# Rewritten closing schedule: tails first in the last block, quarter-block top layers, one load of ids per block

A Trainium2 kernel in Tile, reviewed for correctness before it was run.

## The reference

~~~python
import numpy as np
import jax
import jax.numpy as jnp
def _softmax(x, axis=-1):
    return jax.nn.softmax(x, axis=axis)
def _gelu(x):
    return jax.nn.gelu(x, approximate=True)
def _silu(x):
    return jax.nn.silu(x)
def _sigmoid(x):
    return jax.nn.sigmoid(x)
def _layernorm(x, axis=-1, eps=1e-5):
    m = jnp.mean(x, axis=axis, keepdims=True)
    v = jnp.var(x, axis=axis, keepdims=True)
    return (x - m) / jnp.sqrt(v + eps)
def _scatter_add(tgt, idx, src, axis=0):
    return tgt.at[idx].add(src)
def _segment_sum(src, seg, n):
    return jax.ops.segment_sum(src, seg, n)
kernel_name = 'mk_rec_standalone_d1_rec_7086f9'
def setup_inputs(seed: int = 0):
    np.random.seed(seed)
    _w = jnp.asarray
    def _rec_inputs():
        import jax
        import jax.numpy as jnp
        _rk = jax.random.key(seed)
        r_batch_user = jnp.stack([jax.random.randint(jax.random.fold_in(jax.random.fold_in(_rk, 1), 0), (16384,), 18, 99999, jnp.int32), jax.random.randint(jax.random.fold_in(jax.random.fold_in(_rk, 1), 1), (16384,), 0, 99995, jnp.int32), jax.random.randint(jax.random.fold_in(jax.random.fold_in(_rk, 1), 2), (16384,), 0, 99985, jnp.int32), jax.random.randint(jax.random.fold_in(jax.random.fold_in(_rk, 1), 3), (16384,), 4, 99995, jnp.int32), jax.random.randint(jax.random.fold_in(jax.random.fold_in(_rk, 1), 4), (16384,), 6, 99990, jnp.int32), jax.random.randint(jax.random.fold_in(jax.random.fold_in(_rk, 1), 5), (16384,), 6, 100000, jnp.int32), jax.random.randint(jax.random.fold_in(jax.random.fold_in(_rk, 1), 6), (16384,), 12, 99990, jnp.int32), jax.random.randint(jax.random.fold_in(jax.random.fold_in(_rk, 1), 7), (16384,), 2, 99999, jnp.int32), jax.random.randint(jax.random.fold_in(jax.random.fold_in(_rk, 1), 8), (16384,), 1, 99986, jnp.int32), jax.random.randint(jax.random.fold_in(jax.random.fold_in(_rk, 1), 9), (16384,), 14, 99993, jnp.int32), jax.random.randint(jax.random.fold_in(jax.random.fold_in(_rk, 1), 10), (16384,), 13, 99999, jnp.int32), jax.random.randint(jax.random.fold_in(jax.random.fold_in(_rk, 1), 11), (16384,), 5, 99957, jnp.int32), jax.random.randint(jax.random.fold_in(jax.random.fold_in(_rk, 1), 12), (16384,), 1, 100001, jnp.int32), jax.random.randint(jax.random.fold_in(jax.random.fold_in(_rk, 1), 13), (16384,), 12, 99995, jnp.int32), jax.random.randint(jax.random.fold_in(jax.random.fold_in(_rk, 1), 14), (16384,), 13, 100001, jnp.int32), jax.random.randint(jax.random.fold_in(jax.random.fold_in(_rk, 1), 15), (16384,), 30, 99998, jnp.int32), jax.random.randint(jax.random.fold_in(jax.random.fold_in(_rk, 1), 16), (16384,), 18, 100001, jnp.int32), jax.random.randint(jax.random.fold_in(jax.random.fold_in(_rk, 1), 17), (16384,), 12, 100000, jnp.int32), jax.random.randint(jax.random.fold_in(jax.random.fold_in(_rk, 1), 18), (16384,), 1, 99997, jnp.int32), jax.random.randint(jax.random.fold_in(jax.random.fold_in(_rk, 1), 19), (16384,), 8, 100001, jnp.int32), jax.random.randint(jax.random.fold_in(jax.random.fold_in(_rk, 1), 20), (16384,), 12, 100000, jnp.int32), jax.random.randint(jax.random.fold_in(jax.random.fold_in(_rk, 1), 21), (16384,), 37, 99995, jnp.int32), jax.random.randint(jax.random.fold_in(jax.random.fold_in(_rk, 1), 22), (16384,), 7, 99989, jnp.int32), jax.random.randint(jax.random.fold_in(jax.random.fold_in(_rk, 1), 23), (16384,), 0, 100000, jnp.int32), jax.random.randint(jax.random.fold_in(jax.random.fold_in(_rk, 1), 24), (16384,), 9, 99998, jnp.int32), jax.random.randint(jax.random.fold_in(jax.random.fold_in(_rk, 1), 25), (16384,), 6, 99989, jnp.int32), jax.random.randint(jax.random.fold_in(jax.random.fold_in(_rk, 1), 26), (16384,), 5, 99998, jnp.int32), jax.random.randint(jax.random.fold_in(jax.random.fold_in(_rk, 1), 27), (16384,), 5, 99996, jnp.int32), jax.random.randint(jax.random.fold_in(jax.random.fold_in(_rk, 1), 28), (16384,), 6, 99984, jnp.int32), jax.random.randint(jax.random.fold_in(jax.random.fold_in(_rk, 1), 29), (16384,), 19, 99963, jnp.int32), jax.random.randint(jax.random.fold_in(jax.random.fold_in(_rk, 1), 30), (16384,), 3, 99967, jnp.int32), jax.random.randint(jax.random.fold_in(jax.random.fold_in(_rk, 1), 31), (16384,), 44, 99980, jnp.int32), jax.random.randint(jax.random.fold_in(jax.random.fold_in(_rk, 1), 32), (16384,), 6, 99998, jnp.int32), jax.random.randint(jax.random.fold_in(jax.random.fold_in(_rk, 1), 33), (16384,), 29, 99988, jnp.int32), jax.random.randint(jax.random.fold_in(jax.random.fold_in(_rk, 1), 34), (16384,), 52, 99996, jnp.int32), jax.random.randint(jax.random.fold_in(jax.random.fold_in(_rk, 1), 35), (16384,), 27, 100001, jnp.int32), jax.random.randint(jax.random.fold_in(jax.random.fold_in(_rk, 1), 36), (16384,), 0, 99997, jnp.int32), jax.random.randint(jax.random.fold_in(jax.random.fold_in(_rk, 1), 37), (16384,), 7, 99980, jnp.int32), jax.random.randint(jax.random.fold_in(jax.random.fold_in(_rk, 1), 38), (16384,), 9, 99998, jnp.int32), jax.random.randint(jax.random.fold_in(jax.random.fold_in(_rk, 1), 39), (16384,), 21, 99998, jnp.int32), jax.random.randint(jax.random.fold_in(jax.random.fold_in(_rk, 1), 40), (16384,), 0, 99994, jnp.int32), jax.random.randint(jax.random.fold_in(jax.random.fold_in(_rk, 1), 41), (16384,), 3, 99997, jnp.int32), jax.random.randint(jax.random.fold_in(jax.random.fold_in(_rk, 1), 42), (16384,), 8, 99991, jnp.int32), jax.random.randint(jax.random.fold_in(jax.random.fold_in(_rk, 1), 43), (16384,), 19, 99987, jnp.int32), jax.random.randint(jax.random.fold_in(jax.random.fold_in(_rk, 1), 44), (16384,), 20, 99994, jnp.int32), jax.random.randint(jax.random.fold_in(jax.random.fold_in(_rk, 1), 45), (16384,), 22, 99981, jnp.int32), jax.random.randint(jax.random.fold_in(jax.random.fold_in(_rk, 1), 46), (16384,), 12, 99991, jnp.int32), jax.random.randint(jax.random.fold_in(jax.random.fold_in(_rk, 1), 47), (16384,), 4, 99984, jnp.int32), jax.random.randint(jax.random.fold_in(jax.random.fold_in(_rk, 1), 48), (16384,), 20, 99995, jnp.int32), jax.random.randint(jax.random.fold_in(jax.random.fold_in(_rk, 1), 49), (16384,), 22, 100001, jnp.int32), jax.random.randint(jax.random.fold_in(jax.random.fold_in(_rk, 1), 50), (16384,), 2, 99996, jnp.int32), jax.random.randint(jax.random.fold_in(jax.random.fold_in(_rk, 1), 51), (16384,), 14, 99985, jnp.int32), jax.random.randint(jax.random.fold_in(jax.random.fold_in(_rk, 1), 52), (16384,), 4, 99996, jnp.int32), jax.random.randint(jax.random.fold_in(jax.random.fold_in(_rk, 1), 53), (16384,), 9, 99978, jnp.int32), jax.random.randint(jax.random.fold_in(jax.random.fold_in(_rk, 1), 54), (16384,), 7, 99994, jnp.int32), jax.random.randint(jax.random.fold_in(jax.random.fold_in(_rk, 1), 55), (16384,), 20, 99984, jnp.int32), jax.random.randint(jax.random.fold_in(jax.random.fold_in(_rk, 1), 56), (16384,), 23, 99994, jnp.int32), jax.random.randint(jax.random.fold_in(jax.random.fold_in(_rk, 1), 57), (16384,), 6, 99993, jnp.int32), jax.random.randint(jax.random.fold_in(jax.random.fold_in(_rk, 1), 58), (16384,), 22, 99991, jnp.int32), jax.random.randint(jax.random.fold_in(jax.random.fold_in(_rk, 1), 59), (16384,), 3, 99995, jnp.int32), jax.random.randint(jax.random.fold_in(jax.random.fold_in(_rk, 1), 60), (16384,), 9, 99988, jnp.int32), jax.random.randint(jax.random.fold_in(jax.random.fold_in(_rk, 1), 61), (16384,), 4, 99991, jnp.int32), jax.random.randint(jax.random.fold_in(jax.random.fold_in(_rk, 1), 62), (16384,), 13, 99992, jnp.int32), jax.random.randint(jax.random.fold_in(jax.random.fold_in(_rk, 1), 63), (16384,), 17, 99981, jnp.int32), jax.random.randint(jax.random.fold_in(jax.random.fold_in(_rk, 1), 64), (16384,), 5, 99997, jnp.int32), jax.random.randint(jax.random.fold_in(jax.random.fold_in(_rk, 1), 65), (16384,), 12, 99990, jnp.int32), jax.random.randint(jax.random.fold_in(jax.random.fold_in(_rk, 1), 66), (16384,), 46, 99984, jnp.int32), jax.random.randint(jax.random.fold_in(jax.random.fold_in(_rk, 1), 67), (16384,), 9, 99960, jnp.int32), jax.random.randint(jax.random.fold_in(jax.random.fold_in(_rk, 1), 68), (16384,), 26, 99988, jnp.int32)], axis=1)
        r_batch_label = jax.random.randint(jax.random.fold_in(_rk, 2), (16384, 1), 1, 99989, jnp.int32)
        return r_batch_user, r_batch_label
    r_batch_user, r_batch_label = _rec_inputs()
    def _L0_rec_setup():
        import jax, jax.numpy as jnp
        import numpy as np
        ITEM_NUM = 100000
        E = 96
        FG = [20, 20, 10, 10, 2, 2, 2, 1, 1, 1]
        F = sum(FG)
        G = len(FG)
        B = 8192
        EPS_DICE = 1e-09
        EPS_BN = 1e-05
        def _bn_eval(x, eps):
            return x * (1.0 / np.sqrt(1.0 + eps))
        def _dice(x, alpha, eps):
            p = jax.nn.sigmoid(_bn_eval(x, eps))
            return (alpha * (1.0 - p) + p) * x
        def _forward(batch_user, batch_label, emb, W1, b1, a1, W2, b2, W3, b3, Wf1, bf1, af1, Wf2, bf2, af2, Wf3, bf3, window):
            u = emb[batch_user]
            ql = emb[batch_label[:, 0]]
            q = jnp.broadcast_to(ql[:, None, :], u.shape)
            z = jnp.concatenate([q, u, q - u, q * u], axis=-1)
            h = _dice(z @ W1 + b1, a1, EPS_DICE)
            h = h @ W2 + b2
            att = h @ W3 + b3
            eff = (batch_user < ITEM_NUM)[..., None]
            pre = jnp.where(eff, u * att, 0.0)
            pooled = jnp.einsum('gf,bfe->bge', window, pre).reshape(u.shape[0], G * E)
            x = jnp.concatenate([pooled, ql], axis=-1)
            h = _dice(_bn_eval(x @ Wf1 + bf1, EPS_BN), af1, EPS_DICE)
            h = _dice(_bn_eval(h @ Wf2 + bf2, EPS_BN), af2, EPS_DICE)
            return h @ Wf3 + bf3
        key = jax.random.key(seed)
        k = jax.random.split(key, 16)
        def xav(kk, shape):
            return jax.random.normal(kk, shape, jnp.float32) * np.sqrt(2.0 / (shape[0] + shape[1]))
        emb = jax.random.normal(k[0], (ITEM_NUM + 1, E), jnp.float32) * 0.0001
        W1 = xav(k[1], (4 * E, 64))
        b1 = jnp.zeros((64,), jnp.float32)
        a1 = jax.random.uniform(k[2], (64,), jnp.float32)
        W2 = xav(k[3], (64, 16))
        b2 = jnp.zeros((16,), jnp.float32)
        W3 = xav(k[4], (16, 1))
        b3 = jnp.zeros((1,), jnp.float32)
        Wf1 = xav(k[5], ((G + 1) * E, 200))
        bf1 = jnp.zeros((200,), jnp.float32)
        af1 = jax.random.uniform(k[6], (200,), jnp.float32)
        Wf2 = xav(k[7], (200, 80))
        bf2 = jnp.zeros((80,), jnp.float32)
        af2 = jax.random.uniform(k[8], (80,), jnp.float32)
        Wf3 = xav(k[9], (80, 1))
        bf3 = jnp.zeros((1,), jnp.float32)
        wm = np.zeros((G, F), np.float32)
        s = 0
        for i, f in enumerate(FG):
            wm[i, s:s + f] = 1.0
            s += f
        window = jnp.asarray(wm)
        batch_user = jax.random.randint(k[10], (B, F), 0, ITEM_NUM + 1)
        batch_label = jax.random.randint(k[11], (B, 1), 0, ITEM_NUM)
        return dict(batch_user=batch_user, batch_label=batch_label, emb=emb, W1=W1, b1=b1, a1=a1, W2=W2, b2=b2, W3=W3, b3=b3, Wf1=Wf1, bf1=bf1, af1=af1, Wf2=Wf2, bf2=bf2, af2=af2, Wf3=Wf3, bf3=bf3, window=window)
    _L0_rec_all = _L0_rec_setup()
    _L0_rec_in = {k: v for k, v in _L0_rec_all.items() if k in ('emb', 'W1', 'b1', 'a1', 'W2', 'b2', 'W3', 'b3', 'Wf1', 'bf1', 'af1', 'Wf2', 'bf2', 'af2', 'Wf3', 'bf3', 'window', )}
    del _L0_rec_all
    return {
        "r_batch_user": r_batch_user,
        "r_batch_label": r_batch_label,
        "L0_rec_emb": _L0_rec_in["emb"],
        "L0_rec_W1": _L0_rec_in["W1"],
        "L0_rec_b1": _L0_rec_in["b1"],
        "L0_rec_a1": _L0_rec_in["a1"],
        "L0_rec_W2": _L0_rec_in["W2"],
        "L0_rec_b2": _L0_rec_in["b2"],
        "L0_rec_W3": _L0_rec_in["W3"],
        "L0_rec_b3": _L0_rec_in["b3"],
        "L0_rec_Wf1": _L0_rec_in["Wf1"],
        "L0_rec_bf1": _L0_rec_in["bf1"],
        "L0_rec_af1": _L0_rec_in["af1"],
        "L0_rec_Wf2": _L0_rec_in["Wf2"],
        "L0_rec_bf2": _L0_rec_in["bf2"],
        "L0_rec_af2": _L0_rec_in["af2"],
        "L0_rec_Wf3": _L0_rec_in["Wf3"],
        "L0_rec_bf3": _L0_rec_in["bf3"],
        "L0_rec_window": _L0_rec_in["window"],
    }
def reference(r_batch_user, r_batch_label, L0_rec_emb, L0_rec_W1, L0_rec_b1, L0_rec_a1, L0_rec_W2, L0_rec_b2, L0_rec_W3, L0_rec_b3, L0_rec_Wf1, L0_rec_bf1, L0_rec_af1, L0_rec_Wf2, L0_rec_bf2, L0_rec_af2, L0_rec_Wf3, L0_rec_bf3, L0_rec_window):
    import jax
    import jax.numpy as jnp
    def _L0_rec_ref(batch_user, batch_label, emb, W1, b1, a1, W2, b2, W3, b3, Wf1, bf1, af1, Wf2, bf2, af2, Wf3, bf3, window):
        import jax, jax.numpy as jnp
        import numpy as np
        ITEM_NUM = 100000
        E = 96
        FG = [20, 20, 10, 10, 2, 2, 2, 1, 1, 1]
        F = sum(FG)
        G = len(FG)
        B = 8192
        EPS_DICE = 1e-09
        EPS_BN = 1e-05
        def _bn_eval(x, eps):
            return x * (1.0 / np.sqrt(1.0 + eps))
        def _dice(x, alpha, eps):
            p = jax.nn.sigmoid(_bn_eval(x, eps))
            return (alpha * (1.0 - p) + p) * x
        def _forward(batch_user, batch_label, emb, W1, b1, a1, W2, b2, W3, b3, Wf1, bf1, af1, Wf2, bf2, af2, Wf3, bf3, window):
            u = emb[batch_user]
            ql = emb[batch_label[:, 0]]
            q = jnp.broadcast_to(ql[:, None, :], u.shape)
            z = jnp.concatenate([q, u, q - u, q * u], axis=-1)
            h = _dice(z @ W1 + b1, a1, EPS_DICE)
            h = h @ W2 + b2
            att = h @ W3 + b3
            eff = (batch_user < ITEM_NUM)[..., None]
            pre = jnp.where(eff, u * att, 0.0)
            pooled = jnp.einsum('gf,bfe->bge', window, pre).reshape(u.shape[0], G * E)
            x = jnp.concatenate([pooled, ql], axis=-1)
            h = _dice(_bn_eval(x @ Wf1 + bf1, EPS_BN), af1, EPS_DICE)
            h = _dice(_bn_eval(h @ Wf2 + bf2, EPS_BN), af2, EPS_DICE)
            return h @ Wf3 + bf3
        return _forward(batch_user, batch_label, emb, W1, b1, a1, W2, b2, W3, b3, Wf1, bf1, af1, Wf2, bf2, af2, Wf3, bf3, window)
    y = _L0_rec_ref(r_batch_user, r_batch_label, L0_rec_emb, L0_rec_W1, L0_rec_b1, L0_rec_a1, L0_rec_W2, L0_rec_b2, L0_rec_W3, L0_rec_b3, L0_rec_Wf1, L0_rec_bf1, L0_rec_af1, L0_rec_Wf2, L0_rec_bf2, L0_rec_af2, L0_rec_Wf3, L0_rec_bf3, L0_rec_window)
    return y
~~~

## The kernel before

This version passed the check below.

~~~python
from contextlib import ExitStack
import numpy as np
import concourse.bass as bass
import concourse.tile as tile
from concourse import mybir
from concourse._compat import with_exitstack
from concourse.masks import make_identity
F32 = mybir.dt.float32
I32 = mybir.dt.int32
AF = mybir.ActivationFunctionType
ALU = mybir.AluOpType
PSUM = bass.MemoryType.PSUM
P = 128
B, F, E, G = 16384, 69, 96, 10
ITEM_NUM = 100000
H1, H2 = 64, 16
D1, D2 = 200, 80
DH = D1 // 2
BLK = 512
NBLK = B // BLK
FM = 64
NTAIL = F - FM
NS = BLK // FM
NMAIN = BLK // NS
NCH = NMAIN + NTAIL
NQ = BLK // P
NT = NCH * 4
NCOL = NT + NQ
NPAIR = NBLK * NCH // 2
S_DICE = float(1.0 / np.sqrt(1.0 + 1e-9))
S_BN = float(1.0 / np.sqrt(1.0 + 1e-5))
POOL_LAG = 8
EARLY = 3 * NMAIN // 4
class Pack:
    def __init__(self, **shapes):
        self.places, self.width = {}, 0
        for name, (row, n, m) in shapes.items():
            self.places[name] = slice(row, row + n), slice(self.width, self.width + m)
            self.width += m
    def of(self, tile, name):
        p, c = self.places[name]
        return tile[p, c]
    def fill(self, **values):
        t = np.zeros((P, self.width), np.float32)
        for name, v in values.items():
            p, c = self.places[name]
            t[p, c] = v
        return t
NEAR = Pack(
    W1=(0, E, 4 * H1),
    b1=(E, 1, H1),
    a1=(0, P, 1),
    W2T=(0, H2, 2 * H1),
    W3=(0, H2, 1),
    b2=(0, H2, 1),
    b3=(0, P, 1),
    wtile=(0, P, 2 * G),
)
FAR = Pack(
    wrow=(0, E, NTAIL * G),
    Wf1=(0, E, (G + 1) * D1),
    Wf2=(0, DH, 2 * D2),
    Wf3=(0, D2, 1),
    bf1=(0, DH, 2),
    af1=(0, DH, 2),
    bf2=(0, D2, 1),
    af2=(0, D2, 1),
    bf3=(0, P, 1),
)
@with_exitstack
def rec_kernel(
    ctx: ExitStack,
    tc: tile.TileContext,
    idx: bass.AP,
    emb: bass.AP,
    rows: bass.AP,
    near: bass.AP,
    far: bass.AP,
    out: bass.AP,
):
    nc = tc.nc
    const = ctx.enter_context(tc.tile_pool(name="const", bufs=1))
    ipool = ctx.enter_context(tc.tile_pool(name="ipool", bufs=2))
    upool = ctx.enter_context(tc.tile_pool(name="upool", bufs=14))
    tpool = ctx.enter_context(tc.tile_pool(name="tpool", bufs=5))
    hpool = ctx.enter_context(tc.tile_pool(name="hpool", bufs=3))
    ypool = ctx.enter_context(tc.tile_pool(name="ypool", bufs=8))
    rpool = ctx.enter_context(tc.tile_pool(name="rpool", bufs=2))
    bpool = ctx.enter_context(tc.tile_pool(name="bpool", bufs=2))
    xpool = ctx.enter_context(tc.tile_pool(name="xpool", bufs=1))
    def by_field(ap):
        return ap.rearrange("e (s o) -> e s o", o=1).to_broadcast([ap.shape[0], NS, FM])
    def load_ids(n):
        t = ipool.tile([P, 2, NCOL], I32, tag="ids", name=f"ids{n}")
        nc.sync.dma_start(out=t.rearrange("p b n -> p (b n)"), in_=idx[n // 2])
        return {n: t[:, 0, :], n + 1: t[:, 1, :]}
    ids = load_ids(0)
    wn = const.tile([P, NEAR.width], F32, name="wn")
    nc.sync.dma_start(out=wn, in_=near)
    wf = const.tile([P, FAR.width], F32, name="wf")
    nc.scalar.dma_start(out=wf, in_=far)
    ident = const.tile([P, P], F32, name="ident")
    make_identity(nc, ident)
    w1 = NEAR.of(wn, "W1").rearrange("e (k h) -> e k h", h=H1)
    Cq = const.tile([E + 1, H1], F32, name="Cq")
    nc.vector.tensor_add(Cq[0:E, :], w1[:, 0, :], w1[:, 2, :])
    nc.vector.tensor_copy(Cq[E : E + 1], NEAR.of(wn, "b1"))
    Wp = w1[:, 3, :]
    As = [const.tile([P, NMAIN // 4, H1], F32, name=f"A{i}") for i in range(2)]
    nc.vector.tensor_sub(As[0][0:E, 0, :], w1[:, 1, :], w1[:, 2, :])
    nc.vector.tensor_copy(As[0][0:E, 1:, :], As[0][0:E, 0:1, :].to_broadcast([E, NMAIN // 4 - 1, H1]))
    nc.vector.tensor_copy(As[1][0:E], As[0][0:E])
    A = As[0][0:E, 0, :]
    uTs = [[const.tile([P, 512], F32, name=f"uT{v}_{i}") for i in range(3)] for v in range(4)]
    def ones():
        for i in range(3):
            for v in range(4):
                nc.vector.tensor_copy(
                    uTs[v][i][E:P, :].rearrange("e (s f) -> e s f", f=FM),
                    by_field(ident[E:P, E + v * NS : E + (v + 1) * NS]),
                )
    qTs = []
    for i in range(2):
        t = const.tile([E + 1, BLK], F32, name=f"qT{i}")
        nc.vector.memset(t[E : E + 1, :], 1.0)
        qTs.append(t)
    a1c = NEAR.of(wn, "a1")
    na1c = const.tile([P, 1], F32, name="na1c")
    nc.vector.tensor_scalar(na1c, a1c, -1.0, 1.0, ALU.mult, ALU.add)
    w3 = NEAR.of(wn, "W3")
    w3b = const.tile([H2, E], F32, name="w3b")
    nc.vector.tensor_copy(w3b, w3.to_broadcast([H2, E]))
    b2m = const.tile([H2, P], F32, name="b2m")
    nc.vector.tensor_copy(b2m, NEAR.of(wn, "b2").to_broadcast([H2, P]))
    v2 = const.tile([P, 32], F32, name="v2")
    nc.vector.memset(v2, 0.0)
    vrep = const.tile([P, E], F32, name="vrep")
    bb = const.tile([P, 1], F32, name="bb")
    R = NEAR.of(wn, "wtile")
    wr = FAR.of(wf, "wrow").rearrange("e (f g) -> e f g", g=G)
    wf1 = FAR.of(wf, "Wf1").rearrange("e (k n) -> e k n", n=D1)
    wf2 = FAR.of(wf, "Wf2").rearrange("e (k n) -> e k n", n=D2)
    wf3 = FAR.of(wf, "Wf3")
    bf1c = [FAR.of(wf, "bf1")[:, i : i + 1] for i in range(2)]
    af1c = [FAR.of(wf, "af1")[:, i : i + 1] for i in range(2)]
    bf2c = FAR.of(wf, "bf2")
    af2c = FAR.of(wf, "af2")
    bf3c = FAR.of(wf, "bf3")
    res = const.tile([P, NBLK * NQ], F32, name="res")
    def dice_weights(b, a, name):
        sb, sa, sna = (const.tile(list(b.shape), F32, name=f"{name}_{k}") for k in range(3))
        nc.vector.tensor_scalar_mul(sb, b, S_BN * S_DICE)
        nc.vector.tensor_scalar_mul(sa, a, S_BN)
        nc.vector.tensor_scalar(sna, a, -S_BN, S_BN, ALU.mult, ALU.add)
        return sb, sa, sna
    dice1 = [dice_weights(b, a, f"dice1_{i}") for i, (b, a) in enumerate(zip(bf1c, af1c))]
    dice2 = dice_weights(bf2c, af2c, "dice2")
    with tc.tile_pool(name="prep_ps", bufs=1, space=PSUM) as pps:
        pv = pps.tile([P, E], F32, name="pv")
        nc.tensor.matmul(pv, NEAR.of(wn, "W2T"), w3b, start=True, stop=True)
        nc.vector.tensor_copy(vrep, pv)
        for i in range(2):
            nc.vector.tensor_copy(v2[i * H1 : (i + 1) * H1, i : i + 1], pv[i * H1 : (i + 1) * H1, 0:1])
        pb = pps.tile([P, 1], F32, name="pb")
        nc.tensor.matmul(pb, b2m, w3, start=True, stop=True)
        nc.vector.tensor_add(bb, pb, NEAR.of(wn, "b3"))
    ps_tr = ctx.enter_context(tc.tile_pool(name="ps_tr", bufs=2, space=PSUM))
    ps_h = ctx.enter_context(tc.tile_pool(name="ps_h", bufs=2, space=PSUM))
    ps_x = ctx.enter_context(tc.tile_pool(name="ps_x", bufs=2, space=PSUM))
    ps_acc = ctx.enter_context(tc.tile_pool(name="ps_acc", bufs=1, space=PSUM))
    ps_m = ctx.enter_context(tc.tile_pool(name="ps_m", bufs=1, space=PSUM))
    V = const.tile([E, NTAIL, D1], F32, name="V")
    def tail_weights(f):
        nc.vector.tensor_scalar_mul(V[:, f, :], wf1[:, 0, :], wr[:, f, 0:1])
        for g in range(1, G):
            nc.vector.scalar_tensor_tensor(
                V[:, f, :], wf1[:, g, :], wr[:, f, g : g + 1], V[:, f, :], ALU.mult, ALU.add
            )
    def gather(table, dst, index):
        nc.gpsimd.indirect_dma_start(
            out=dst,
            out_offset=None,
            in_=table,
            in_offset=bass.IndirectOffsetOnAxis(ap=index, axis=0),
        )
    def chunk(c):
        n, k = divmod(c, NCH)
        if n == NBLK - 1 and k >= EARLY:
            k = NMAIN + k - EARLY if k < EARLY + NTAIL else k - NTAIL
        return n, k
    def head_gather(n):
        q = bpool.tile([P, NQ, E], F32, tag="q", name=f"q{n}")
        for k in range(NQ):
            gather(emb, q[:, k, :], ids[n][:, NT + k : NT + k + 1])
        return q
    def head_turn(n, q):
        pq = ps_x.tile([E, BLK], F32, tag="x", name=f"pq{n}")
        for k in range(NQ):
            nc.tensor.transpose(pq[:, k * P : (k + 1) * P], q[:, k, :], ident)
        nc.vector.tensor_copy(qTs[n % 2][0:E, 0:BLK], pq)
    def head_rows(n):
        for h in range(2):
            pc = ps_x.tile([P, NMAIN // 8, H1], F32, tag="x", name=f"pc{n}_{h}")
            for k in range(NMAIN // 8):
                x = (h * NMAIN // 8 + k) * 4 * NS
                nc.tensor.matmul(pc[E:P, k, :], qTs[n % 2][:, x : x + 4 * NS], Cq, start=True, stop=True)
            nc.scalar.copy(As[n % 2][E:P, h * NMAIN // 8 : (h + 1) * NMAIN // 8, :], pc[E:P])
    turns = [0] * 4
    def room(k):
        v = k % 4 if k < NMAIN else turns.index(min(turns))
        turns[v] += 1
        return uTs[v][turns[v] % len(uTs[v])]
    def fetch(i):
        u = upool.tile([P, 8, E], F32, tag="u", name=f"u{i}")
        uT = []
        quT = tpool.tile([E, 2, 512], F32, tag="quT", name=f"quT{i}")
        for j in range(2):
            n, k = chunk(2 * i + j)
            ptr = ps_tr.tile([E, 512], F32, tag="tr", name=f"ptr{i}_{j}")
            for t in range(4):
                gather(rows, u[:, 4 * j + t, :], ids[n][:, 4 * k + t : 4 * k + t + 1])
                nc.tensor.transpose(ptr[:, t * P : (t + 1) * P], u[:, 4 * j + t, :], ident)
            q = qTs[n % 2][0:E]
            if k < NMAIN:
                nc.vector.tensor_tensor(
                    quT[:, j, :].rearrange("e (s f) -> e s f", f=FM),
                    ptr.rearrange("e (s f) -> e s f", f=FM),
                    by_field(q[:, k * NS : (k + 1) * NS]),
                    ALU.mult,
                )
            else:
                nc.vector.tensor_tensor(quT[:, j, :], ptr, q[:, 0:BLK], ALU.mult)
            uT.append(room(k))
            nc.scalar.copy(uT[j][0:E], ptr)
        return u, uT, quT
    def hidden(i, uT, quT):
        ph = ps_h.tile([P, 512], F32, tag="h", name=f"ph{i}")
        places = [chunk(2 * i + j) for j in range(2)]
        sums = [ph[j * H1 : (j + 1) * H1, :] for j in range(2)]
        for (n, k), p in zip(places, sums):
            if k >= NMAIN:
                nc.tensor.matmul(p, Cq, qTs[n % 2], start=True, stop=False)
        for j, ((n, k), p) in enumerate(zip(places, sums)):
            if k < NMAIN:
                nc.tensor.matmul(p, As[n % 2][:, k // 4, :], uT[j], start=True, stop=False)
            else:
                nc.tensor.matmul(p, A, uT[j][0:E], start=False, stop=False)
        for j, p in enumerate(sums):
            nc.tensor.matmul(p, Wp, quT[:, j, :], start=False, stop=True)
        y = ypool.tile([P, 512], F32, tag="y", name=f"y{i}")
        nc.scalar.activation(y, ph, AF.Sigmoid, scale=S_DICE)
        nc.scalar.activation(y, y, AF.Identity, bias=a1c, scale=na1c)
        nc.vector.tensor_mul(y, ph, y)
        return y
    def attend_rows(b, ys):
        pr = ps_x.tile([P, 512], F32, tag="x", name=f"prow{b}")
        for k, y in enumerate(ys):
            nc.tensor.matmul(pr[32 * k : 32 * (k + 1), :], v2, y, start=True, stop=True)
        row = rpool.tile([P, 512], F32, tag="row", name=f"row{b}")
        nc.scalar.copy(row, pr)
        return row
    def attend_tail(i, j, y, uT):
        n, k = chunk(2 * i + j)
        pa = ps_x.tile([E, 512], F32, tag="x", name=f"pa{i}_{j}")
        nc.tensor.matmul(pa, vrep[j * H1 : (j + 1) * H1, :], y[j * H1 : (j + 1) * H1, :], start=True, stop=True)
        nc.vector.scalar_tensor_tensor(pres[n][:, k - NMAIN, :], pa, bb[0:E], uT[j][0:E], ALU.add, ALU.mult)
    def spread(b, row):
        pt = ps_x.tile([P, 4, 4, 32], F32, tag="x", name=f"patt{b}")
        for t in range(4):
            nc.tensor.transpose(pt[:, t].rearrange("p k j -> p (k j)"), row[:, t * P : (t + 1) * P], ident)
        rw = rpool.tile([P, 16, 2, 2 * G], F32, tag="rw", name=f"rw{b}")
        for j in range(2):
            nc.vector.scalar_tensor_tensor(
                rw[:, :, j, :],
                pt.rearrange("p t k j -> p (t k) j")[:, :, j : j + 1].to_broadcast([P, 16, 2 * G]),
                bb,
                R.rearrange("p (o g) -> p o g", o=1).to_broadcast([P, 16, 2 * G]),
                ALU.add,
                ALU.mult,
            )
        return rw
    def pool(i, u, rw):
        todo = [(j, *chunk(2 * i + j)) for j in range(2)]
        todo = [(j, n, k) for j, n, k in todo if k < NMAIN]
        if not todo:
            return
        pa = ps_acc.tile([E, 2, NS, G], F32, tag="acc", name=f"acc{i}")
        for j, n, k in todo:
            for t in range(4):
                nc.tensor.matmul(
                    pa[:, j, 2 * t : 2 * t + 2, :].rearrange("e n g -> e (n g)"),
                    u[:, 4 * j + t, :],
                    rw[:, 4 * t + i % 4, j, :],
                    start=True,
                    stop=True,
                )
        if len(todo) == 2:
            _, n, k = todo[0]
            nc.vector.tensor_copy(
                pooled[n][:, :, k * NS : (k + 2) * NS].rearrange("e g s -> e s g"),
                pa.rearrange("e j s g -> e (j s) g"),
            )
        else:
            j, n, k = todo[0]
            nc.vector.tensor_copy(
                pooled[n][:, :, k * NS : (k + 1) * NS].rearrange("e g s -> e s g"), pa[:, j]
            )
    def dice(x, g, p, b, weights):
        sb, sa, sna = weights
        nc.scalar.activation(g, p, AF.Sigmoid, bias=sb, scale=S_BN * S_DICE)
        nc.scalar.activation(g, g, AF.Identity, bias=sa, scale=sna)
        nc.vector.scalar_tensor_tensor(x, p, b, g, ALU.add, ALU.mult)
    KTOP = G + 1 + NTAIL
    def top1(n, cols, h, part, p1):
        if part == 0:
            p1 = ps_m.tile([DH, BLK], F32, tag="m", name=f"p1_{n}_{h}_{cols.start}")[:, cols]
        for k in range(part * KTOP // 4, (part + 1) * KTOP // 4):
            if k <= G:
                w, x = wf1[:, k], pooled[n][:, k, cols] if k < G else qTs[n % 2][0:E, cols]
            else:
                w, x = V[:, k - G - 1], pres[n][:, k - G - 1, cols]
            nc.tensor.matmul(p1, w[:, h * DH : (h + 1) * DH], x, start=(k == 0), stop=(k == KTOP - 1))
        if part < 3:
            return p1
        g1 = xpool.tile([DH, BLK], F32, tag="g1", name=f"g1_{n}_{h}_{cols.start}")[:, cols]
        dice(x1s[n][:, h, cols], g1, p1, bf1c[h], dice1[h])
    def top2(n, cols):
        x2 = xpool.tile([D2, BLK], F32, tag="x2", name=f"x2_{n}_{cols.start}")[:, cols]
        g2 = xpool.tile([DH, BLK], F32, tag="g1", name=f"g2_{n}_{cols.start}")[0:D2, cols]
        p2 = ps_m.tile([D2, BLK], F32, tag="m", name=f"p2_{n}_{cols.start}")[:, cols]
        for i in range(2):
            nc.tensor.matmul(p2, wf2[:, i, :], x1s[n][:, i, cols], start=(i == 0), stop=(i == 1))
        dice(x2, g2, p2, bf2c, dice2)
        return x2
    def top3(n, cols, x2):
        k0, k1 = cols.start // P, cols.stop // P
        p3 = ps_m.tile([P, k1 - k0], F32, tag="m", name=f"p3_{n}_{cols.start}")
        for k in range(k1 - k0):
            nc.tensor.matmul(p3[:, k : k + 1], x2[:, k * P : (k + 1) * P], wf3, start=True, stop=True)
        nc.vector.tensor_scalar(res[:, n * NQ + k0 : n * NQ + k1], p3, bf3c, None, ALU.add)
    def store():
        p4 = ps_m.tile([NBLK * NQ, P], F32, tag="m", name="p4")
        nc.tensor.transpose(p4, res, ident)
        r = xpool.tile([NBLK * NQ, P], F32, tag="g1", name="r")
        nc.vector.tensor_copy(r, p4)
        nc.sync.dma_start(out=out.rearrange("(m p) o -> m (p o)", p=P), in_=r)
    pooled, pres, x1s, x2s, qs, us, hs, ys, bands, rws, p1s = ({} for _ in range(11))
    def top_steps(n, cols):
        def half(h, part):
            if n not in x1s:
                x1s[n] = xpool.tile([DH, 2, BLK], F32, tag="x1", name=f"x1_{n}")
            p1s[n] = top1(n, cols, h, part, p1s.get(n))
        steps = [lambda h=h, part=part: half(h, part) for h in range(2) for part in range(4)]
        steps.append(lambda: x2s.__setitem__(n, top2(n, cols)))
        steps.append(lambda: top3(n, cols, x2s.pop(n)))
        return steps
    plan = {}
    def at(step, work):
        plan.setdefault(step, []).append(work)
    for n in range(NBLK):
        first, end = n * NCH // 2, ((n + 1) * NCH - 1) // 2
        if n > 0:
            if n % 2 == 0:
                at(first - 24, lambda n=n: ids.update(load_ids(n)))
            at(first - 14, lambda n=n: qs.__setitem__(n, head_gather(n)))
            at(first - 11, lambda n=n: head_turn(n, qs.pop(n)))
            at(first - 9, lambda n=n: head_rows(n))
        if n < NBLK - 1:
            for s, work in enumerate(top_steps(n, slice(0, BLK))):
                at(end + POOL_LAG + 4 + s, work)
        else:
            for s, work in enumerate(top_steps(n, slice(0, BLK // 2))):
                at(NPAIR - 7 + s, work)
            for s, work in enumerate(top_steps(n, slice(BLK // 2, BLK))):
                at(end + POOL_LAG + 1 + s, work)
    for f in range(NTAIL):
        at(2 + 2 * f, lambda f=f: tail_weights(f))
    with tc.manual_schedule():
        qs[0] = head_gather(0)
        head_turn(0, qs.pop(0))
        head_rows(0)
        ones()
        for i in range(NPAIR + POOL_LAG + 16):
            if 0 <= i - POOL_LAG < NPAIR and i - POOL_LAG in us:
                k = i - POOL_LAG
                pool(k, us.pop(k), rws[k // 4])
            if 0 <= i - 3 < NPAIR and (i - 3) % 4 == 3:
                b = (i - 3) // 4
                bands[b] = attend_rows(b, [ys[4 * b + k] for k in range(4)])
            if 0 <= i - 3 < NPAIR:
                k = i - 3
                uT = hs.pop(k)[0]
                for j in range(2):
                    if chunk(2 * k + j)[1] >= NMAIN:
                        attend_tail(k, j, ys[k], uT)
            if 0 <= i - 4 < NPAIR and (i - 4) % 4 == 3:
                b = (i - 4) // 4
                rws[b] = spread(b, bands.pop(b))
                for k in range(4):
                    ys.pop(4 * b + k)
            if 0 <= i - 2 < NPAIR:
                ys[i - 2] = hidden(i - 2, *hs[i - 2])
            if i == NPAIR - 1:
                for k in range(i - 7, i - 3):
                    pool(k, us.pop(k), rws[k // 4])
            if i < NPAIR:
                for j in range(2):
                    n, k = chunk(2 * i + j)
                    if n not in pooled:
                        pooled[n] = bpool.tile([E, G, BLK], F32, tag="pooled", name=f"pooled{n}")
                        pres[n] = xpool.tile([E, NTAIL, BLK], F32, tag="pre", name=f"pre{n}")
                u, uT, quT = fetch(i)
                us[i], hs[i] = u, (uT, quT)
            for work in plan.pop(i, []):
                work()
        store()
    assert not plan
def kernel(**inputs):
    import concourse.bacc as bacc
    from concourse.bass_utils import run_bass_kernel_spmd
    x = {k.removeprefix("L0_rec_").removeprefix("r_"): np.asarray(v) for k, v in inputs.items()}
    user = x["batch_user"].reshape(NBLK, BLK, F)
    main = user[:, :, :FM].reshape(NBLK, NMAIN * 4, P).transpose(0, 2, 1)
    tail = user[:, :, FM:].reshape(NBLK, NQ, P, NTAIL).transpose(0, 2, 3, 1).reshape(NBLK, P, NTAIL * NQ)
    labels = x["batch_label"].reshape(NBLK, NQ, P).transpose(0, 2, 1)
    window = x["window"]
    wtile = np.zeros((2, FM, 2, G), np.float32)
    for n in range(2):
        wtile[n, :, n, :] = window[:, :FM].T
    ids = np.concatenate([main, tail, labels], axis=2)
    def side_by_side(a, n):
        return a.reshape(n, -1, a.shape[1]).transpose(1, 0, 2).reshape(-1, n * a.shape[1])
    arrays = {
        "idx": ids.reshape(NBLK // 2, 2, P, NCOL).transpose(0, 2, 1, 3).reshape(NBLK // 2, P, 2 * NCOL),
        "emb": x["emb"],
        "rows": np.concatenate([x["emb"][:ITEM_NUM], np.zeros((1, E), np.float32)], axis=0),
        "near": NEAR.fill(
            W1=side_by_side(x["W1"], 4),
            b1=x["b1"],
            a1=np.tile(x["a1"], 2)[:, None],
            W2T=np.tile(x["W2"].T, 2),
            W3=x["W3"],
            b2=x["b2"][:, None],
            b3=x["b3"],
            wtile=wtile.reshape(P, 2 * G),
        ),
        "far": FAR.fill(
            wrow=window[:, FM:].T.reshape(-1),
            Wf1=side_by_side(x["Wf1"], G + 1),
            Wf2=side_by_side(x["Wf2"], 2),
            Wf3=x["Wf3"],
            bf1=x["bf1"].reshape(2, DH).T,
            af1=x["af1"].reshape(2, DH).T,
            bf2=x["bf2"][:, None],
            af2=x["af2"][:, None],
            bf3=x["bf3"],
        ),
    }
    arrays = {f"in_{k}": np.ascontiguousarray(v) for k, v in arrays.items()}
    nc = bacc.Bacc("TRN2", target_bir_lowering=False, num_devices=1)
    args = [
        nc.dram_tensor(k, v.shape, mybir.dt.from_np(v.dtype), kind="ExternalInput").ap() for k, v in arrays.items()
    ]
    out = nc.dram_tensor("out_0", (B, 1), F32, kind="ExternalOutput").ap()
    with tile.TileContext(nc) as tc:
        rec_kernel(tc, *args, out)
    r = run_bass_kernel_spmd(nc, [arrays], core_ids=[0])
    return r.results[0]["out_0"]
~~~

## The change

The change shortens the end of the kernel. The last block handles its five tail fields first, and its top layers run in quarters of 128 samples. The last eight pairs get a hand-written order with shorter lags and two-pair attention bands. The first 127 output rows are stored together while the last quarter finishes and stores its own 128 values, and ids are now loaded one block at a time.

~~~diff
--- before.py
+++ after.py
@@ -29,9 +29,9 @@
 NPAIR = NBLK * NCH // 2
 S_DICE = float(1.0 / np.sqrt(1.0 + 1e-9))
 S_BN = float(1.0 / np.sqrt(1.0 + 1e-5))
 POOL_LAG = 8
-EARLY = 3 * NMAIN // 4
+CLOSE = 8
 class Pack:
     def __init__(self, **shapes):
         self.places, self.width = {}, 0
         for name, (row, n, m) in shapes.items():
@@ -90,12 +90,12 @@
     xpool = ctx.enter_context(tc.tile_pool(name="xpool", bufs=1))
     def by_field(ap):
         return ap.rearrange("e (s o) -> e s o", o=1).to_broadcast([ap.shape[0], NS, FM])
     def load_ids(n):
-        t = ipool.tile([P, 2, NCOL], I32, tag="ids", name=f"ids{n}")
-        nc.sync.dma_start(out=t.rearrange("p b n -> p (b n)"), in_=idx[n // 2])
-        return {n: t[:, 0, :], n + 1: t[:, 1, :]}
-    ids = load_ids(0)
+        t = ipool.tile([P, NCOL], I32, tag="ids", name=f"ids{n}")
+        nc.sync.dma_start(out=t, in_=idx[n])
+        return t
+    ids = {0: load_ids(0)}
     wn = const.tile([P, NEAR.width], F32, name="wn")
     nc.sync.dma_start(out=wn, in_=near)
     wf = const.tile([P, FAR.width], F32, name="wf")
     nc.scalar.dma_start(out=wf, in_=far)
@@ -184,10 +184,10 @@
             in_offset=bass.IndirectOffsetOnAxis(ap=index, axis=0),
         )
     def chunk(c):
         n, k = divmod(c, NCH)
-        if n == NBLK - 1 and k >= EARLY:
-            k = NMAIN + k - EARLY if k < EARLY + NTAIL else k - NTAIL
+        if n == NBLK - 1:
+            k = (k - NTAIL) % NCH
         return n, k
     def head_gather(n):
         q = bpool.tile([P, NQ, E], F32, tag="q", name=f"q{n}")
         for k in range(NQ):
@@ -209,13 +209,15 @@
     def room(k):
         v = k % 4 if k < NMAIN else turns.index(min(turns))
         turns[v] += 1
         return uTs[v][turns[v] % len(uTs[v])]
-    def fetch(i):
+    def fetch(i, between=None):
         u = upool.tile([P, 8, E], F32, tag="u", name=f"u{i}")
         uT = []
         quT = tpool.tile([E, 2, 512], F32, tag="quT", name=f"quT{i}")
         for j in range(2):
+            if j == 1 and between:
+                between()
             n, k = chunk(2 * i + j)
             ptr = ps_tr.tile([E, 512], F32, tag="tr", name=f"ptr{i}_{j}")
             for t in range(4):
                 gather(rows, u[:, 4 * j + t, :], ids[n][:, 4 * k + t : 4 * k + t + 1])
@@ -251,36 +253,42 @@
         nc.scalar.activation(y, ph, AF.Sigmoid, scale=S_DICE)
         nc.scalar.activation(y, y, AF.Identity, bias=a1c, scale=na1c)
         nc.vector.tensor_mul(y, ph, y)
         return y
-    def attend_rows(b, ys):
-        pr = ps_x.tile([P, 512], F32, tag="x", name=f"prow{b}")
-        for k, y in enumerate(ys):
-            nc.tensor.matmul(pr[32 * k : 32 * (k + 1), :], v2, y, start=True, stop=True)
-        row = rpool.tile([P, 512], F32, tag="row", name=f"row{b}")
+    def attend_rows(b, n):
+        pr = ps_x.tile([P, 512], F32, tag="x", name=f"prow{b}")[0 : 32 * n]
+        for k in range(n):
+            nc.tensor.matmul(pr[32 * k : 32 * (k + 1), :], v2, ys[b + k], start=True, stop=True)
+        row = rpool.tile([P, 512], F32, tag="row", name=f"row{b}")[0 : 32 * n]
         nc.scalar.copy(row, pr)
-        return row
+        bands[b] = row
     def attend_tail(i, j, y, uT):
         n, k = chunk(2 * i + j)
         pa = ps_x.tile([E, 512], F32, tag="x", name=f"pa{i}_{j}")
         nc.tensor.matmul(pa, vrep[j * H1 : (j + 1) * H1, :], y[j * H1 : (j + 1) * H1, :], start=True, stop=True)
         nc.vector.scalar_tensor_tensor(pres[n][:, k - NMAIN, :], pa, bb[0:E], uT[j][0:E], ALU.add, ALU.mult)
-    def spread(b, row):
-        pt = ps_x.tile([P, 4, 4, 32], F32, tag="x", name=f"patt{b}")
+    def spread(b, n):
+        row = bands.pop(b)
+        pt = ps_x.tile([P, 4, n, 32], F32, tag="x", name=f"patt{b}")
         for t in range(4):
-            nc.tensor.transpose(pt[:, t].rearrange("p k j -> p (k j)"), row[:, t * P : (t + 1) * P], ident)
-        rw = rpool.tile([P, 16, 2, 2 * G], F32, tag="rw", name=f"rw{b}")
+            nc.tensor.transpose(
+                pt[:, t].rearrange("p k j -> p (k j)"), row[:, t * P : (t + 1) * P], ident[0 : 32 * n, 0 : 32 * n]
+            )
+        rw = rpool.tile([P, 16, 2, 2 * G], F32, tag="rw", name=f"rw{b}")[:, 0 : 4 * n]
         for j in range(2):
             nc.vector.scalar_tensor_tensor(
                 rw[:, :, j, :],
-                pt.rearrange("p t k j -> p (t k) j")[:, :, j : j + 1].to_broadcast([P, 16, 2 * G]),
+                pt.rearrange("p t k j -> p (t k) j")[:, :, j : j + 1].to_broadcast([P, 4 * n, 2 * G]),
                 bb,
-                R.rearrange("p (o g) -> p o g", o=1).to_broadcast([P, 16, 2 * G]),
+                R.rearrange("p (o g) -> p o g", o=1).to_broadcast([P, 4 * n, 2 * G]),
                 ALU.add,
                 ALU.mult,
             )
-        return rw
-    def pool(i, u, rw):
+        for k in range(n):
+            rws[b + k] = rw[:, k::n]
+            ys.pop(b + k)
+    def pool(i):
+        u, rw = us.pop(i), rws.pop(i)
         todo = [(j, *chunk(2 * i + j)) for j in range(2)]
         todo = [(j, n, k) for j, n, k in todo if k < NMAIN]
         if not todo:
             return
@@ -289,9 +297,9 @@
             for t in range(4):
                 nc.tensor.matmul(
                     pa[:, j, 2 * t : 2 * t + 2, :].rearrange("e n g -> e (n g)"),
                     u[:, 4 * j + t, :],
-                    rw[:, 4 * t + i % 4, j, :],
+                    rw[:, t, j, :],
                     start=True,
                     stop=True,
                 )
         if len(todo) == 2:
@@ -314,12 +322,14 @@
     def top1(n, cols, h, part, p1):
         if part == 0:
             p1 = ps_m.tile([DH, BLK], F32, tag="m", name=f"p1_{n}_{h}_{cols.start}")[:, cols]
         for k in range(part * KTOP // 4, (part + 1) * KTOP // 4):
-            if k <= G:
-                w, x = wf1[:, k], pooled[n][:, k, cols] if k < G else qTs[n % 2][0:E, cols]
+            if k < NTAIL:
+                w, x = V[:, k], pres[n][:, k, cols]
+            elif k == NTAIL:
+                w, x = wf1[:, G], qTs[n % 2][0:E, cols]
             else:
-                w, x = V[:, k - G - 1], pres[n][:, k - G - 1, cols]
+                w, x = wf1[:, k - NTAIL - 1], pooled[n][:, k - NTAIL - 1, cols]
             nc.tensor.matmul(p1, w[:, h * DH : (h + 1) * DH], x, start=(k == 0), stop=(k == KTOP - 1))
         if part < 3:
             return p1
         g1 = xpool.tile([DH, BLK], F32, tag="g1", name=f"g1_{n}_{h}_{cols.start}")[:, cols]
@@ -337,84 +347,113 @@
         p3 = ps_m.tile([P, k1 - k0], F32, tag="m", name=f"p3_{n}_{cols.start}")
         for k in range(k1 - k0):
             nc.tensor.matmul(p3[:, k : k + 1], x2[:, k * P : (k + 1) * P], wf3, start=True, stop=True)
         nc.vector.tensor_scalar(res[:, n * NQ + k0 : n * NQ + k1], p3, bf3c, None, ALU.add)
-    def store():
-        p4 = ps_m.tile([NBLK * NQ, P], F32, tag="m", name="p4")
-        nc.tensor.transpose(p4, res, ident)
-        r = xpool.tile([NBLK * NQ, P], F32, tag="g1", name="r")
+    def store(n):
+        p4 = ps_m.tile([n, P], F32, tag="m", name="p4")
+        nc.tensor.transpose(p4, res[:, 0:n], ident)
+        r = xpool.tile([n, P], F32, tag="g1", name="r")
         nc.vector.tensor_copy(r, p4)
-        nc.sync.dma_start(out=out.rearrange("(m p) o -> m (p o)", p=P), in_=r)
+        nc.sync.dma_start(out=out[0 : n * P].rearrange("(m p) o -> m (p o)", p=P), in_=r)
+    def top3_last(x2):
+        p3 = ps_m.tile([1, P], F32, tag="m", name="p3_last")
+        nc.tensor.matmul(p3, wf3, x2, start=True, stop=True)
+        r = xpool.tile([1, P], F32, tag="r1", name="r1")
+        nc.vector.tensor_scalar(r, p3, bf3c[0:1], None, ALU.add)
+        nc.sync.dma_start(out=out[B - P :].rearrange("p o -> o p"), in_=r)
     pooled, pres, x1s, x2s, qs, us, hs, ys, bands, rws, p1s = ({} for _ in range(11))
     def top_steps(n, cols):
         def half(h, part):
             if n not in x1s:
                 x1s[n] = xpool.tile([DH, 2, BLK], F32, tag="x1", name=f"x1_{n}")
             p1s[n] = top1(n, cols, h, part, p1s.get(n))
         steps = [lambda h=h, part=part: half(h, part) for h in range(2) for part in range(4)]
         steps.append(lambda: x2s.__setitem__(n, top2(n, cols)))
-        steps.append(lambda: top3(n, cols, x2s.pop(n)))
+        if n * BLK + cols.stop < B:
+            steps.append(lambda: top3(n, cols, x2s.pop(n)))
+        else:
+            steps.append(lambda: top3_last(x2s.pop(n)))
         return steps
+    def rows_of(b, n):
+        return lambda: attend_rows(b, n)
+    def spread_of(b, n):
+        return lambda: spread(b, n)
+    def pool_of(k):
+        return lambda: pool(k)
+    def hidden_of(k):
+        return lambda: ys.__setitem__(k, hidden(k, *hs[k]))
+    def tails_of(k):
+        def work():
+            uT = hs.pop(k)[0]
+            for j in range(2):
+                if chunk(2 * k + j)[1] >= NMAIN:
+                    attend_tail(k, j, ys[k], uT)
+        return work
+    def fetch_of(k, between=()):
+        def work():
+            for j in range(2):
+                n = chunk(2 * k + j)[0]
+                if n not in pooled:
+                    pooled[n] = bpool.tile([E, G, BLK], F32, tag="pooled", name=f"pooled{n}")
+                    pres[n] = xpool.tile([E, NTAIL, BLK], F32, tag=f"pre{n == NBLK - 1}", name=f"pre{n}")
+            u, uT, quT = fetch(k, lambda: [w() for w in between])
+            us[k], hs[k] = u, (uT, quT)
+        return work
     plan = {}
-    def at(step, work):
-        plan.setdefault(step, []).append(work)
+    def at(step, *work):
+        plan.setdefault(step, []).extend(work)
+    close = NPAIR - CLOSE
+    for i in range(close):
+        if i >= POOL_LAG:
+            at(i, pool_of(i - POOL_LAG))
+        if i >= 3 and (i - 3) % 4 == 3:
+            at(i, rows_of(i - 6, 4))
+        if i >= 3:
+            at(i, tails_of(i - 3))
+        if i >= 4 and (i - 4) % 4 == 3:
+            at(i, spread_of(i - 7, 4))
+        if i >= 2:
+            at(i, hidden_of(i - 2))
+        at(i, fetch_of(i))
+    c = close
+    at(c, pool_of(c - 8), pool_of(c - 7), tails_of(c - 3), hidden_of(c - 2), fetch_of(c))
+    at(c + 1, pool_of(c - 6), pool_of(c - 5), tails_of(c - 2), hidden_of(c - 1), fetch_of(c + 1))
+    at(c + 2, rows_of(c - 4, 4), tails_of(c - 1), hidden_of(c), spread_of(c - 4, 4), pool_of(c - 4), fetch_of(c + 2))
+    at(c + 3, pool_of(c - 3), pool_of(c - 2), hidden_of(c + 1), fetch_of(c + 3, [hidden_of(c + 2)]))
+    at(c + 4, pool_of(c - 1), fetch_of(c + 4, [hidden_of(c + 3)]))
+    at(c + 5, rows_of(c, 4), spread_of(c, 4), pool_of(c), fetch_of(c + 5, [hidden_of(c + 4)]))
+    at(c + 6, pool_of(c + 1), pool_of(c + 2), fetch_of(c + 6, [hidden_of(c + 5)]))
+    at(c + 7, pool_of(c + 3), rows_of(c + 4, 2), fetch_of(c + 7, [spread_of(c + 4, 2), hidden_of(c + 6)]))
     for n in range(NBLK):
         first, end = n * NCH // 2, ((n + 1) * NCH - 1) // 2
         if n > 0:
-            if n % 2 == 0:
-                at(first - 24, lambda n=n: ids.update(load_ids(n)))
+            at(first - 20, lambda n=n: ids.__setitem__(n, load_ids(n)))
             at(first - 14, lambda n=n: qs.__setitem__(n, head_gather(n)))
             at(first - 11, lambda n=n: head_turn(n, qs.pop(n)))
             at(first - 9, lambda n=n: head_rows(n))
         if n < NBLK - 1:
             for s, work in enumerate(top_steps(n, slice(0, BLK))):
                 at(end + POOL_LAG + 4 + s, work)
-        else:
-            for s, work in enumerate(top_steps(n, slice(0, BLK // 2))):
-                at(NPAIR - 7 + s, work)
-            for s, work in enumerate(top_steps(n, slice(BLK // 2, BLK))):
-                at(end + POOL_LAG + 1 + s, work)
     for f in range(NTAIL):
         at(2 + 2 * f, lambda f=f: tail_weights(f))
+    quarter = [top_steps(NBLK - 1, slice(r * P, (r + 1) * P)) for r in range(NQ)]
+    for s in range(10):
+        at(c - 4 + s // 3, quarter[0][s])
+        at(c + s // 3, quarter[1][s])
+    d = NPAIR
+    at(d, pool_of(c + 4), hidden_of(c + 7), pool_of(c + 5), *quarter[2][0:4], rows_of(c + 6, 2), *quarter[2][4:8])
+    at(d, spread_of(c + 6, 2), quarter[2][8], *quarter[3][0:1])
+    at(d, pool_of(c + 6), pool_of(c + 7))
+    at(d, quarter[2][9], lambda: store(B // P - 1))
+    at(d, *quarter[3][1:])
     with tc.manual_schedule():
         qs[0] = head_gather(0)
         head_turn(0, qs.pop(0))
         head_rows(0)
         ones()
-        for i in range(NPAIR + POOL_LAG + 16):
-            if 0 <= i - POOL_LAG < NPAIR and i - POOL_LAG in us:
-                k = i - POOL_LAG
-                pool(k, us.pop(k), rws[k // 4])
-            if 0 <= i - 3 < NPAIR and (i - 3) % 4 == 3:
-                b = (i - 3) // 4
-                bands[b] = attend_rows(b, [ys[4 * b + k] for k in range(4)])
-            if 0 <= i - 3 < NPAIR:
-                k = i - 3
-                uT = hs.pop(k)[0]
-                for j in range(2):
-                    if chunk(2 * k + j)[1] >= NMAIN:
-                        attend_tail(k, j, ys[k], uT)
-            if 0 <= i - 4 < NPAIR and (i - 4) % 4 == 3:
-                b = (i - 4) // 4
-                rws[b] = spread(b, bands.pop(b))
-                for k in range(4):
-                    ys.pop(4 * b + k)
-            if 0 <= i - 2 < NPAIR:
-                ys[i - 2] = hidden(i - 2, *hs[i - 2])
-            if i == NPAIR - 1:
-                for k in range(i - 7, i - 3):
-                    pool(k, us.pop(k), rws[k // 4])
-            if i < NPAIR:
-                for j in range(2):
-                    n, k = chunk(2 * i + j)
-                    if n not in pooled:
-                        pooled[n] = bpool.tile([E, G, BLK], F32, tag="pooled", name=f"pooled{n}")
-                        pres[n] = xpool.tile([E, NTAIL, BLK], F32, tag="pre", name=f"pre{n}")
-                u, uT, quT = fetch(i)
-                us[i], hs[i] = u, (uT, quT)
+        for i in range(NPAIR + 1):
             for work in plan.pop(i, []):
                 work()
-        store()
     assert not plan
 def kernel(**inputs):
     import concourse.bacc as bacc
     from concourse.bass_utils import run_bass_kernel_spmd
@@ -430,9 +469,9 @@
     ids = np.concatenate([main, tail, labels], axis=2)
     def side_by_side(a, n):
         return a.reshape(n, -1, a.shape[1]).transpose(1, 0, 2).reshape(-1, n * a.shape[1])
     arrays = {
-        "idx": ids.reshape(NBLK // 2, 2, P, NCOL).transpose(0, 2, 1, 3).reshape(NBLK // 2, P, 2 * NCOL),
+        "idx": ids,
         "emb": x["emb"],
         "rows": np.concatenate([x["emb"][:ITEM_NUM], np.zeros((1, E), np.float32)], axis=0),
         "near": NEAR.fill(
             W1=side_by_side(x["W1"], 4),
~~~

## The check

The check is the build for the chip, then a run in the instruction-level simulator with its race detector on. The run must end, and the outputs must be finite and agree with the reference within bounds. The ways it can end:

A. it passes
B. a data race: two accesses to the same memory (SBUF, PSUM or DRAM) that nothing orders, a PSUM bank conflict among them
C. a semaphore race: a wait that different increments can meet, or an increment or clear that is not ordered with a wait and can change what the wait sees
D. deadlock or hang: instructions wait on each other for ever, whether the build finds the cycle, the simulator stops, or the run times out
E. NaN or inf turns up in an output or on the way
F. wrong values: finite, but they differ from the reference by more than the check allows
G. a read of memory that was never written or still holds another tile's data, or an access out of bounds
H. the build refuses the kernel: no space, an operand or instruction that the hardware rules do not allow, or a check of the builder such as low-precision accumulation
I. the chip stops the program with an error

## The review, before the run

**SBUF space, the place that deserves the least trust.** `tag=f"pre{n == NBLK - 1}"` splits one tag into `preFalse` and `preTrue` in a pool with `bufs=1`. Each is 5·512·4 = 10240 bytes per partition. The split is needed, because the last block writes its tails (pairs 1069–1071) before block 30's top layers read theirs (within steps 1081–1086). Both tiles are therefore live at once.

Bytes per partition, rounded up to 32:
- `const` holds about 55488: `wf` 9696, `As` 8192, `uTs` 24576, `qT` 4096, `V` 4000, `wn` 1888 and small tiles.
- `ipool` holds 2·1120 = 2240, down from 4480.
- `upool` holds 14·3072 = 43008, `tpool` 5·4096 = 20480 and `ypool` 8·2048 = 16384.
- `rpool` holds 4096 + 5120 = 9216.
- `bpool` holds 3072 + 2·20480 = 44032.
- `xpool` holds 20480 + 4096 + 2048 + 2048 + 512 (`r1`) = 29184, up from 18432.

The total is about 220032. The earlier version needed about 211520. The Trainium skill's SBUF page gives 224 KiB active on trn2, less 16 KiB of DMA descriptor scratch, which leaves about 208 KiB. The earlier version fits with some 1.5 KB to spare. This one is over by some 7 KB, since halving `ids` returns only 2240 of the 10752 bytes added. No pool's `bufs` was lowered.

**PSUM slot order in `ps_m` (`bufs=1`).** This is a second serious doubt. At step `d`, `*quarter[3][0:1]` writes four matmuls into a new `p1` of tag `m`. That tile stays open until part 3, in `quarter[3][1:]`. Between the two come `quarter[2][9]`, whose `top3` takes tag `m` for `p3`, and `store`, which takes it for `p4`. The only slot is held by a `p1` whose last reader comes later. If `manual_schedule` keeps TensorE in code order, no order satisfies this and the build should report a deadlock over slots. It resolves only if the later parts of `p1` may move ahead of `p3`. Space is the more basic check and should be refused first.

**Other PSUM use.** Tags tr 2, h 2, x 2, acc 1 and m 1 still make eight banks. Block 30's top layers (1081–1090), `quarter[0]` (1092–1095) and `quarter[1]` (1096–1099) do not overlap in `m`.

**Closing order, safe.** With c = 1096:
- `hidden_of` covers every pair once, and bands c−4, c, c+4 and c+6 have all their `ys` before `rows_of`.
- `pool_of` runs for every pair after its `spread`.
- `rw` slots are free when needed: the pools of `rw(c)` end at step c+7, and `spread(c+6, 2)` comes at `d`.
- `upool`, `tpool` and `ypool` reuse stays within their counts.

**Last block, safe.** `k = (k - NTAIL) % NCH` gives tails 64–68 and then mains 0–63, with both main chunks of a pair in one block. Quarter r reads the pooled columns of chunks 16r to 16r+15, and those pools precede it. `quarter[3][0]` reads only `pres` 0–3, so it may precede the last pools.

**Ids, safe.** `ids` of block n replaces block n−2 at `first - 20`, after its last gather. `head_gather` at `first - 14` follows the load. The host layout `[NBLK, P, NCOL]` matches `idx[n]`.

**Shapes and unwritten data, safe.**
- A two-pair band copies only rows 0–63 and transposes with `ident[0:64, 0:64]`.
- `rw[:, k::n]` yields four entries, which matches `rw[:, t, j, :]`.
- `store(127)` reads only the 127 written columns of `res`.
- `top3_last` produces `[1, 128]` from `wf3` and `x2`, and writes rows disjoint from the first store.

**Numerics, safe.** `top1` only permutes the 16 fp32 accumulations. Its start and stop flags still fall on k = 0 and k = 15.

**Races and semaphores, safe.** All waits are generated from tile accesses, and the kernel adds none by hand.

Chances: A 10%, B 1%, C 1%, D 25%, E 1%, F 2%, G 2%, H 57%, I 1%.

Forecast: H

## The result

The version was refused by the build.

~~~text
ValueError: Not enough space for pool "xpool" with 28.5 kb per partition, max_allocated=0 in MemoryType.SB. There was 21.46875 kb per partition left
  Pool allocated at kernel.py:90
  line 505, in kernel: rec_kernel(tc, *args, out)
~~~

## The repair

A later version passed the same check. Against the failing version:

~~~diff
--- before.py
+++ after.py
@@ -82,9 +82,9 @@
     const = ctx.enter_context(tc.tile_pool(name="const", bufs=1))
     ipool = ctx.enter_context(tc.tile_pool(name="ipool", bufs=2))
     upool = ctx.enter_context(tc.tile_pool(name="upool", bufs=14))
-    tpool = ctx.enter_context(tc.tile_pool(name="tpool", bufs=5))
+    tpool = ctx.enter_context(tc.tile_pool(name="tpool", bufs=4))
     hpool = ctx.enter_context(tc.tile_pool(name="hpool", bufs=3))
-    ypool = ctx.enter_context(tc.tile_pool(name="ypool", bufs=8))
+    ypool = ctx.enter_context(tc.tile_pool(name="ypool", bufs=6))
     rpool = ctx.enter_context(tc.tile_pool(name="rpool", bufs=2))
     bpool = ctx.enter_context(tc.tile_pool(name="bpool", bufs=2))
     xpool = ctx.enter_context(tc.tile_pool(name="xpool", bufs=1))
@@ -349,9 +349,9 @@
             nc.tensor.matmul(p3[:, k : k + 1], x2[:, k * P : (k + 1) * P], wf3, start=True, stop=True)
         nc.vector.tensor_scalar(res[:, n * NQ + k0 : n * NQ + k1], p3, bf3c, None, ALU.add)
     def store(n):
-        p4 = ps_m.tile([n, P], F32, tag="m", name="p4")
+        p4 = ps_x.tile([n, P], F32, tag="x", name="p4")
         nc.tensor.transpose(p4, res[:, 0:n], ident)
-        r = xpool.tile([n, P], F32, tag="g1", name="r")
+        r = xpool.tile([n, P], F32, tag="r", name="r")
         nc.vector.tensor_copy(r, p4)
         nc.sync.dma_start(out=out[0 : n * P].rearrange("(m p) o -> m (p o)", p=P), in_=r)
     def top3_last(x2):
@@ -441,10 +441,8 @@
         at(c + s // 3, quarter[1][s])
     d = NPAIR
     at(d, pool_of(c + 4), hidden_of(c + 7), pool_of(c + 5), *quarter[2][0:4], rows_of(c + 6, 2), *quarter[2][4:8])
-    at(d, spread_of(c + 6, 2), quarter[2][8], *quarter[3][0:1])
-    at(d, pool_of(c + 6), pool_of(c + 7))
-    at(d, quarter[2][9], lambda: store(B // P - 1))
-    at(d, *quarter[3][1:])
+    at(d, quarter[2][8], spread_of(c + 6, 2), quarter[2][9], quarter[3][0])
+    at(d, pool_of(c + 6), pool_of(c + 7), lambda: store(B // P - 1), *quarter[3][1:])
     with tc.manual_schedule():
         qs[0] = head_gather(0)
         head_turn(0, qs.pop(0))
~~~

## Which parts matter

Each of these was run through the same check:

- only the part of the repair at lines 85 to 87 (from `tpool = ctx.enter_context(tc.tile_pool(name="tpool", bufs=5))`) of the failing version: deadlocked ("DeadlockException: Deadlock detected! / Tile p3_31_256_72698 (needed by I-72699, InstMatmult from kernel.py::349) is waiting for a slot of tag 'm' of pool 'ps_m' (bufs=1); all of that tag's slots are held by p1_31_0_384_72673. / If the tiles on a line above must be live at the same time, raise bufs= for their tag or give some of them another tag.")
- only the part of the repair at lines 352 to 354 (from `p4 = ps_m.tile([n, P], F32, tag="m", name="p4")`) of the failing version: was refused by the build, as before
- only the part of the repair at lines 444 to 447 (from `at(d, spread_of(c + 6, 2), quarter[2][8], *quarter[3][0:1])`) of the failing version: was refused by the build, as before
- the repair without its part at lines 85 to 87 (from `tpool = ctx.enter_context(tc.tile_pool(name="tpool", bufs=5))`) of the failing version: was refused by the build, as before
- the repair without its part at lines 352 to 354 (from `p4 = ps_m.tile([n, P], F32, tag="m", name="p4")`) of the failing version: deadlocked ("DeadlockException: Deadlock detected! / Tile p4_72701 (needed by I-72702, InstMatmult from kernel.py::353) is waiting for a slot of tag 'm' of pool 'ps_m' (bufs=1); all of that tag's slots are held by p1_31_0_384_72676. / If the tiles on a line above must be live at the same time, raise bufs= for their tag or give some of them another tag.")
- the repair without its part at lines 444 to 447 (from `at(d, spread_of(c + 6, 2), quarter[2][8], *quarter[3][0:1])`) of the failing version: deadlocked ("DeadlockException: Deadlock detected! / Tile p3_31_256_72698 (needed by I-72699, InstMatmult from kernel.py::349) is waiting for a slot of tag 'm' of pool 'ps_m' (bufs=1); all of that tag's slots are held by p1_31_0_384_72673. / If the tiles on a line above must be live at the same time, raise bufs= for their tag or give some of them another tag.")

## Why

**The fault.** The change makes `xpool` larger than the SBUF left for it. Two lines add to it:
- `tag=f"pre{n == NBLK - 1}"` turns one tag into two, in a pool with `bufs=1`. A `[E, NTAIL, BLK]` fp32 tile takes 5·512·4 = 10240 bytes per partition, and there are now two.
- `r = xpool.tile([1, P], F32, tag="r1", name="r1")` adds a tag of 512 bytes.

**The arithmetic.** `xpool` now needs 20480 (the two `pre` tags) + 4096 (`x1`) + 2048 (`g1`) + 2048 (`x2`) + 512 (`r1`) = 29184 bytes, which is the message's 28.5 kb. The message leaves 21.46875 kb, or 21984 bytes, so 7200 are missing. Halving the ids tile gave back 2·1120 = 2240 bytes against 10752 added.

The earlier version therefore had 21984 − 2240 = 19744 bytes for an `xpool` of 18432, a margin of 1312. `xpool` is the last SBUF pool entered, so the refusal falls on its line.

The second `pre` slot belongs to the new order. Block 31 writes its tails from step 1072, while block 30's top layers read `pre30` from step 1081. Going back to one tag would break that order (not run).

**Lines that remove the refusal.** `tpool` goes from 5 to 4 buffers, saving 4096 bytes. `ypool` goes from 8 to 6, saving another 4096. That leaves 21984 + 8192 = 30176 bytes, while the repaired `xpool` needs 29696 with its new tag `r`. One cut alone gives 26080, which is too little (not run separately).

The runs agree. The repair without these lines was refused. With only these lines the refusal is gone and a deadlock appears. The cut is a real cure: the tiles then fit, and the full repair passed with fewer buffers.

**The second fault, hidden behind the first.** The other two parts free no SBUF (the new tag `r` even adds 512 bytes), and each alone was "refused by the build, as before". They cure a deadlock over the single slot of tag `m` in `ps_m`. In the failing version's code order at step `d`:
1. `*quarter[3][0:1]` writes part 0 of `p1_31_0_384` and takes the slot.
2. `quarter[2][9]` needs the slot for `p3_31_256`.
3. `store(B // P - 1)` needs it for `p4`.
4. `*quarter[3][1:]` holds the remaining matmuls of that `p1` and the `dice` that last reads it.

The holder comes first. `p3` waits for its slot, and the work that would free it stands later in the code. The deadlock shows that this later work was not moved ahead.

Moving `quarter[2][9]` ahead of `quarter[3][0]` cures the wait of `p3`. The store still lies between part 0 and the rest, so `p4` moves to `ps_x`, tag `x`, with two slots. The runs without each part deadlock on `p3` and on `p4` respectively, so both are needed to pass.

**Not settled.** The runs do not separate `tag="r"` from the move of `p4`. By the code, `r` under `g1` would make the next `g1` tile wait for the output DMA, but that was not run. The swap of `spread_of(c + 6, 2)` with `quarter[2][8]` was not tried alone either. No timing is shown for the smaller pools.

## On a chip

The build refuses the kernel, so no program reaches the chip. The limit is not a mere formality: the Trainium skill's SBUF page gives 224 KiB active less 16 KiB of DMA-descriptor scratch, and with 7200 bytes missing the pools would need about 220192 bytes against those 212992, if that is the limit the build applies. If they were placed within the 224 KiB regardless (not run), they would overlap the scratch that holds the descriptor rings of the `nc.gpsimd.indirect_dma_start` gathers.

## The review in hindsight

The review was right in letter and cause. The deciding step was to read `tag=f"pre{n == NBLK - 1}"` as a second 10240-byte slot and then add up every pool. Its `xpool` figure of 29184 bytes is exactly the tool's 28.5 kb, and "over by some 7 KB" matches the 7200 bytes missing. It also noted that halving `ids` repays only 2240 of 10752 bytes and that no `bufs` was lowered.

The sum for the other pools is 190848. If the limit is 212992, the message implies 191008, a difference of 160 bytes that changes nothing.

Its second doubt was a real fault too. It named part 0 of quarter 3's `p1` as holder, with `p3` and `p4` behind it in tag `m`, and the runs of parts confirm both waits. It left open whether later parts of `p1` could move ahead of `p3`; the deadlock shows they did not. It also ranked the two correctly: space is refused first, and the deadlock shows only once space is mended.

## What to carry to other kernels

When a change splits a tag or adds one, price each tag as its largest tile times `bufs` and add up every pool, especially when the earlier version fitted with little to spare. The pool named in the refusal is the one that no longer fits, and the bytes may be found in other pools. When a tile of a one-slot tag is filled in several parts on an engine kept in code order, as under `manual_schedule`, no other tile of that tag may first be written on that engine between its first part and its last part. A refusal over space can hide such a deadlock, so trace the slot order even after finding the first fault.
